# A change to a kernel

A Trainium2 kernel in raw Bass for eight cores. Each change is traced through the code before it is run; then its result is given, and at the end why.

## The inputs

From the reference program:

~~~python
kernel_name = 'mk_dlrm_tower_d1_rec_r8_9e8cac'
~~~

The reference program's inputs, by name, type and shape, before any split over the cores:

~~~text
dense_ctx: float32 [2048, 16]
ids: int32 [2048, 40]
tbl_0: float32 [12500, 32]
tbl_1: float32 [125000, 32]
tbl_2: float32 [12500, 32]
tbl_3: float32 [1250, 32]
tbl_4: float32 [125000, 32]
tbl_5: float32 [1250, 32]
tbl_6: float32 [1000, 32]
tbl_7: float32 [1250, 32]
tbl_8: float32 [1000, 32]
tbl_9: float32 [1250, 32]
tbl_10: float32 [1000, 32]
tbl_11: float32 [1000, 32]
tbl_12: float32 [1000, 32]
tbl_13: float32 [125000, 32]
tbl_14: float32 [125000, 32]
tbl_15: float32 [1000, 32]
tbl_16: float32 [12500, 32]
tbl_17: float32 [12500, 32]
tbl_18: float32 [1250, 32]
tbl_19: float32 [1000, 32]
tbl_20: float32 [12500, 32]
tbl_21: float32 [1000, 32]
tbl_22: float32 [1000, 32]
tbl_23: float32 [1000, 32]
tbl_24: float32 [125000, 32]
tbl_25: float32 [1000, 32]
tbl_26: float32 [12500, 32]
tbl_27: float32 [12500, 32]
tbl_28: float32 [125000, 32]
tbl_29: float32 [12500, 32]
tbl_30: float32 [12500, 32]
tbl_31: float32 [1000, 32]
tbl_32: float32 [1250, 32]
tbl_33: float32 [1000, 32]
tbl_34: float32 [12500, 32]
tbl_35: float32 [12500, 32]
tbl_36: float32 [1000, 32]
tbl_37: float32 [1000, 32]
tbl_38: float32 [12500, 32]
tbl_39: float32 [1000, 32]
W_top1: float32 [32, 512]
b_top1: float32 [512]
W_top2: float32 [512, 256]
b_top2: float32 [256]
W_top3: float32 [256, 1]
L0_rec_W: float32 [780, 32, 32]
L0_rec_dense_w: float32 [780, 16]
L0_rec_dense_b: float32 [16]
L0_rec_gamma: float32 [16]
L0_rec_beta: float32 [16]
~~~

## The kernel

This version passes the check below.

~~~python
from contextlib import ExitStack
import concourse.bass as bass
from concourse import mybir
F32 = mybir.dt.float32
F32R = mybir.dt.float32r
I32 = mybir.dt.int32
U16 = mybir.dt.uint16
ALU = mybir.AluOpType
ACT = mybir.ActivationFunctionType
CORES = 8
P = 128
BATCH = 2048
NB = BATCH // CORES
BT = NB // P
FIELDS = 40
E = 32
D = 16
LN_EPS = 0.001
HID1, HID2 = 512, 256
M1, M2 = HID1 // P, HID2 // P
CF = P // E
CHUNKS = FIELDS // CF
BATCHES = [(J, Is) for J in range(CHUNKS) for Is in [(I, I + 1) if I < J else (I,) for I in range(0, J + 1, 2)]]
OPS = [(J, [(r, I) for r in rs for I in Is if CF * I + r < CF * J + CF - 1]) for J, Is in BATCHES for rs in ((0, 1), (2, 3))]
NO, N_BATCH = len(OPS), len(BATCHES)
FIRST_BATCH = [min(b for b in range(N_BATCH) if BATCHES[b][0] == J) for J in range(CHUNKS)]
UNIT0 = [sum(len(us) for _, us in OPS[:o]) for o in range(NO)]
NU = sum(len(us) for _, us in OPS)
W_BLOCK0 = [J * (J + 1) // 2 for J in range(CHUNKS + 1)]
T_RING, PROD_RING, RED_LAG = 3, 6, 2
def tile_of(o, n):
    return (n + len(OPS[o - 1][1]) * (o % 2)) % CF
TILE_UNITS = [[UNIT0[o] + n for o in range(NO) for n in range(len(OPS[o][1])) if tile_of(o, n) == tile]
              for tile in range(CF)]
FIELDS_1000 = [6, 8, 10, 11, 12, 15, 19, 21, 22, 23, 25, 31, 33, 36, 37, 39]
FIELDS_1250 = [3, 5, 7, 9, 18, 32]
GATHER_FIELDS = [f for f in range(FIELDS) if f not in FIELDS_1000 + FIELDS_1250]
HOT_CHUNKS = (0, 2, 3, 6, 8, 9)
HOT_K = {0: 8, 2: 8, 3: 8, 6: 8, 8: 10, 9: 10}
HOT_N = {0: 4, 2: 4, 3: 4, 6: 4, 8: 4, 9: 2}
ONES = [(J, k) for J in HOT_CHUNKS for k in range(HOT_K[J])]
ONES_RING = 12
DVE_HOT = (0, 2)
ACT_HOT = (3, 6, 8, 9)
ROW_BLOCKS = 10
GATHER_CHUNKS = (1, 4, 5, 7, 9)
GATHER_C0 = {1: 0, 4: 0, 5: 0, 7: 0, 9: 2}
ORDER = (FIELDS_1000[0:4] + GATHER_FIELDS[0:4] + FIELDS_1000[4:12] + GATHER_FIELDS[4:12] + FIELDS_1000[12:16]
         + GATHER_FIELDS[12:16] + FIELDS_1250 + GATHER_FIELDS[16:18])
TBL0 = {J: sum(HOT_N[i] * HOT_K[i] for i in HOT_CHUNKS if i < J) for J in HOT_CHUNKS}
TBL_BLOCKS = sum(HOT_N[i] * HOT_K[i] for i in HOT_CHUNKS)
W_CHUNKS = [0, 3, 5, 7, 8, CHUNKS]
W_PARTS = [(W_BLOCK0[a], W_BLOCK0[b]) for a, b in zip(W_CHUNKS, W_CHUNKS[1:])]
DW_CHUNKS = [0, 4, 6, 8, CHUNKS]
DW_PARTS = [(UNIT0[2 * FIRST_BATCH[a]], UNIT0[2 * FIRST_BATCH[b]] if b < CHUNKS else NU)
            for a, b in zip(DW_CHUNKS, DW_CHUNKS[1:])]
LOADS = [
    ('idx', 0), ('row_no', 0), ('ids', 0), ('ids', 3), ('table', 0), ('ident', 0), ('w', 0), ('ids', 2), ('table', 2),
    ('dw', 0), ('table', 3), ('w', 1), ('ids', 6), ('w', 2), ('dw', 1), ('table', 6), ('ids', 8), ('w', 3), ('table', 8),
    ('dw', 2), ('ids', 9), ('table', 9), ('w', 4), ('const', 0), ('dw', 3),
]
_PAIRS = [('ones', q) for q, (J, k) in enumerate(ONES) if J in ACT_HOT and k % 2 == 0]
ACT_STEPS = (_PAIRS[0:2] + [('copy', 0), ('copy', 1)] + _PAIRS[2:3] + [('copy', 2)] + _PAIRS[3:4] + [('copy', 3)]
             + _PAIRS[4:5] + [('copy', 4)] + _PAIRS[5:7] + [('copy', 5)] + _PAIRS[7:8] + [('copy', 6)]
             + _PAIRS[8:11] + [('copy', 7)] + _PAIRS[11:13] + [('copy', 8)] + _PAIRS[13:18] + [('copy', 9)])
PE_AFTER = {FIRST_BATCH[J] - 1: J for J in range(1, CHUNKS)}
WARM_START, WARM_NORM = 34, 3
ADD_BEFORE = 1
def dlrm_tower(nc, dram, y_out):
    with ExitStack() as stack:
        def sb(name, shape, dt=F32):
            return stack.enter_context(nc.sbuf_tensor(name, shape, dt))
        def psum(name, shape):
            return stack.enter_context(nc.psum_tensor(name, shape, F32))
        def sem(name):
            return stack.enter_context(nc.semaphore(name))
        t_ps = psum("t_ps", [P, T_RING, 2, 2, NB])
        h_ps = psum("h_ps", [P, 512])
        plain_ps = psum("plain_ps", [P, 2, NB])
        w = sb("w", [P, W_BLOCK0[CHUNKS], P])
        dw = sb("dw", [P, NU * D])
        idx = sb("idx", [P, len(GATHER_FIELDS) * BT], I32)
        x_rows = sb("x_rows", [P, len(GATHER_CHUNKS), BT, P])
        hot_ids = sb("hot_ids", [P, len(HOT_CHUNKS), CF * NB], U16)
        row_no = sb("row_no", [P, 2, ROW_BLOCKS])
        hot_tbl = sb("hot_tbl", [P, TBL_BLOCKS, E])
        hot_ones = sb("hot_ones", [P, ONES_RING, CF, NB])
        one = sb("one", [P, 1])
        x_cols = sb("x_cols", [P, CHUNKS, NB])
        prod = sb("prod", [P, PROD_RING, CF, NB])
        ident = sb("ident", [P, P])
        warm = sb("warm", [P, NB], F32R)
        h_sb = sb("h_sb", [P, NB])
        sel_sb = sb("sel_sb", [P, D])
        sel_t = sb("sel_t", [D, P])
        centre = sb("centre", [D, D])
        sel_c = sb("sel_c", [P, D])
        stats = sb("stats", [P, BT, 6])
        mv = sb("mv", [P, BT, 2])
        eps = sb("eps", [P, 1])
        std = sb("std", [P, BT])
        inv = sb("inv", [P, BT])
        no_use = sb("no_use", [P, 1])
        scaled = sb("scaled", [D, NB])
        normed = sb("normed", [D, NB])
        gamma_sb = sb("gamma_sb", [D, 1])
        beta_sb = sb("beta_sb", [D, 1])
        cat_t = sb("cat_t", [2 * D, NB])
        a1 = sb("a1", [P, M1, NB])
        a2 = sb("a2", [P, M2, NB])
        y_sb = sb("y_sb", [1, NB])
        w1_sb = sb("w1_sb", [2 * D, HID1])
        b1_sb = sb("b1_sb", [P, M1])
        w2_sb = sb("w2_sb", [P, M1, HID2])
        b2_sb = sb("b2_sb", [P, M2])
        w3_sb = sb("w3_sb", [P, M2])
        s_ids = sem("s_ids")
        s_ident_in = sem("s_ident_in")
        s_dw = [sem(f"s_dw{n}") for n in range(len(DW_PARTS))]
        s_const = sem("s_const")
        s_row_no = sem("s_row_no")
        s_hot_ids = {J: sem(f"s_hot_ids{J}") for J in HOT_CHUNKS}
        s_hot_tbl = {J: sem(f"s_hot_tbl{J}") for J in HOT_CHUNKS}
        s_ones_dve = sem("s_ones_dve")
        s_ones_act = sem("s_ones_act")
        s_far = sem("s_far")
        s_one = sem("s_one")
        s_picked = sem("s_picked")
        s_w = [sem(f"s_w{n}") for n in range(len(W_PARTS))]
        s_x = {J: sem(f"s_x{J}") for J in GATHER_CHUNKS}
        s_warm = sem("s_warm")
        s_plain = sem("s_plain")
        s_cols = sem("s_cols")
        s_t = sem("s_t")
        s_prod = sem("s_prod")
        s_red = sem("s_red")
        s_ones = sem("s_ones")
        s_h = sem("s_h")
        s_z = sem("s_z")
        s_eps = sem("s_eps")
        s_stats = sem("s_stats")
        s_var = sem("s_var")
        s_inv = sem("s_inv")
        s_beta = sem("s_beta")
        s_centre = sem("s_centre")
        s_sel_c = sem("s_sel_c")
        s_centred = sem("s_centred")
        s_scaled = sem("s_scaled")
        s_inv_cols = sem("s_inv_cols")
        s_normed = sem("s_normed")
        s_std = sem("s_std")
        s_h1 = sem("s_h1")
        s_a1 = sem("s_a1")
        s_h2 = sem("s_h2")
        s_a2 = sem("s_a2")
        s_yps = sem("s_yps")
        s_y = sem("s_y")
        s_out = sem("s_out")
        CONSTS = [(sel_sb[:], "sel"), (sel_t[:], "sel_t"), (centre[:], "centre"), (gamma_sb[:], "gamma"),
                  (beta_sb[:], "beta"), (cat_t[D:2 * D, :], "ctx_in"), (w1_sb[:], "w1"), (b1_sb[:], "b1"), (w2_sb[:], "w2"),
                  (b2_sb[:], "b2"), (w3_sb[:], "w3")]
        N_CONST = len(CONSTS)
        GATHERED = {J: 16 * BT * (CF - GATHER_C0[J]) for J in GATHER_CHUNKS}
        def slots_of(o):
            n = len(OPS[o][1])
            if len(BATCHES[o // 2][1]) == 1:
                return t_ps[:, o % T_RING, 0:n, 0, :]
            return t_ps[:, o % T_RING].rearrange("p n s b -> p (n s) b")[:, 0:n, :]
        t_banks = t_ps[:].rearrange("p o n s b -> p (o n) (s b)")
        z_ps = plain_ps[:, 0, 0:BT * D].rearrange("p (t d) -> p t d", d=D)
        sel_c_ps = plain_ps[:, 1, 0:D]
        centred_ps = t_banks[0:D, 0, 0:NB]
        inv_ps = t_banks[0:D, 1, 0:NB]
        h1_ps = [t_banks[:, 2 + m, 0:NB] for m in range(M1)]
        h2_ps = [[t_banks[:, 0, 0:P], t_banks[:, 1, 0:P]], [h_ps[:, 0:P], plain_ps[:, 0, 0:P]]]
        y_ps = [t_banks[0:1, 2, 0:P], t_banks[0:1, 3, 0:P]]
        block = stack.enter_context(nc.Block())
        @block.sync
        def _(sp):
            for step, n in LOADS:
                if step == 'ids':
                    h, cols = HOT_CHUNKS.index(n), HOT_N[n] * NB
                    sp.dma_start(hot_ids[:, h, 0:cols],
                                 dram["hot_ids"][h:h + 1, 0:cols].to_broadcast([P, cols])).then_inc(s_hot_ids[n], 16)
                elif step == 'row_no':
                    sp.dma_start(row_no[:].rearrange("p s k -> p (s k)"), dram["row_no"]).then_inc(s_row_no, 16)
                elif step == 'ident':
                    sp.dma_start(ident[:, :], dram["ident"]).then_inc(s_ident_in, 16)
                elif step == 'idx':
                    sp.dma_start(idx[:, :], dram["ids_in"]).then_inc(s_ids, 16)
                elif step == 'table':
                    b0, b1 = TBL0[n], TBL0[n] + HOT_N[n] * HOT_K[n]
                    sp.dma_start(hot_tbl[:, b0:b1, :].rearrange("p b e -> p (b e)"),
                                 dram["hot_tables"][:, b0 * E:b1 * E]).then_inc(s_hot_tbl[n], 16)
                elif step == 'w':
                    g0, g1 = W_PARTS[n]
                    sp.dma_start(w[:, g0:g1, :].rearrange("p g c -> p (g c)"), dram["w"][:, g0 * P:g1 * P]).then_inc(s_w[n], 16)
                elif step == 'dw':
                    cols = slice(DW_PARTS[n][0] * D, DW_PARTS[n][1] * D)
                    sp.dma_start(dw[:, cols], dram["dw"][:, cols]).then_inc(s_dw[n], 16)
                else:
                    for dst, src in CONSTS:
                        sp.dma_start(dst, dram[src]).then_inc(s_const, 16)
            sp.wait_ge(s_y, BT)
            sp.dma_start(y_out, y_sb[:, :]).then_inc(s_out, 16)
            sp.wait_ge(s_out, 16)
        @block.gpsimd
        def _(pool):
            pool.wait_ge(s_ids, 16)
            at = -1
            for n, J in enumerate(GATHER_CHUNKS):
                for t in range(BT):
                    for c in range(GATHER_C0[J], CF):
                        at += 1
                        pool.indirect_dma_start(
                            x_rows[:, n, t, E * c:E * c + E], None, dram[f"tbl_{ORDER[CF * J + c]}"],
                            bass.IndirectOffsetOnAxis(ap=idx[:, at:at + 1], axis=0),
                        ).then_inc(s_x[J], 16)
        @block.scalar
        def _(act):
            def copy_y(t):
                act.wait_ge(s_yps, t + 1)
                nc.scalar.activation(y_sb[:, t * P:t * P + P], y_ps[t], ACT.Copy).then_inc(s_y, 1)
            act.wait_ge(s_row_no, 16)
            act.wait_ge(s_one, 1)
            pairs = 0
            for step, n in ACT_STEPS:
                if step == 'copy':
                    if n in GATHER_CHUNKS:
                        act.wait_ge(s_plain, sum(J in GATHER_CHUNKS for J in range(n + 1)))
                    else:
                        act.wait_ge(s_picked, ONES.index((n, HOT_K[n] - 1)) + 1)
                    nc.scalar.activation(x_cols[:, n, :], plain_ps[:, 0, :], ACT.Copy).then_inc(s_cols, 1)
                    continue
                J, k0 = ONES[n]
                cols = HOT_N[J] * NB
                if k0 == 0:
                    act.wait_ge(s_hot_ids[J], 16)
                slot = n % ONES_RING
                act.wait_ge(s_picked, n + 2 - ONES_RING)
                for k in (k0, k0 + 1):
                    last = nc.scalar.activation(hot_ones[:, slot + k - k0].rearrange("p c b -> p (c b)")[:, 0:cols],
                                                hot_ids[:, HOT_CHUNKS.index(J), 0:cols], ACT.Abs, bias=row_no[:, 1, k:k + 1])
                last.then_inc(s_far, 1)
                pairs += 1
                act.wait_ge(s_far, pairs)
                both = hot_ones[:, slot:slot + 2].rearrange("p s c b -> p s (c b)")[:, :, 0:cols]
                nc.scalar.activation(both, both, ACT.Relu, bias=one[:, 0:1], scale=-1.0).then_inc(s_ones_act, 1)
            act.wait_ge(s_const, 16 * N_CONST)
            act.wait_ge(s_eps, 1)
            nc.scalar.activation(no_use[:, :], eps[:, :], ACT.Sqrt)
            nc.scalar.activation(cat_t[0:D, :], beta_sb[:, :].to_broadcast([D, NB]), ACT.Copy).then_inc(s_beta, 1)
            act.wait_ge(s_centre, 1)
            nc.scalar.activation(sel_c[:, :], sel_c_ps, ACT.Copy).then_inc(s_sel_c, 1)
            act.wait_ge(s_red, NO)
            nc.scalar.activation(h_sb[:, :], h_ps[:, 0:NB], ACT.Copy).then_inc(s_h, 1)
            act.wait_ge(s_var, 1)
            nc.scalar.activation(std[:, :], mv[:, :, 1], ACT.Sqrt, bias=eps[:, :]).then_inc(s_std, 1)
            for m in range(M1):
                act.wait_ge(s_h1, m + 1)
                nc.scalar.activation(a1[:, m, :], h1_ps[m], ACT.Relu, bias=b1_sb[:, m:m + 1]).then_inc(s_a1, 1)
            for t in range(BT):
                rows = slice(t * P, t * P + P)
                for m in range(M2):
                    act.wait_ge(s_h2, M2 * t + m + 1)
                    nc.scalar.activation(a2[:, m, rows], h2_ps[t][m], ACT.Relu, bias=b2_sb[:, m:m + 1]).then_inc(s_a2, 1)
                if t:
                    copy_y(t - 1)
            copy_y(BT - 1)
        @block.vector
        def _(dve):
            nc.vector.memset(warm[:, :].bitcast(F32), 1.0).then_inc(s_warm, 1)
            nc.vector.memset(h_ps[:, 0:NB], 1.0).then_inc(s_ones, 1)
            nc.vector.memset(one[:, :], 1.0).then_inc(s_one, 1)
            nc.vector.memset(eps[:, :], LN_EPS).then_inc(s_eps, 1)
            dve.wait_ge(s_row_no, 16)
            for q, (J, k) in enumerate(ONES):
                if J not in DVE_HOT:
                    continue
                if k == 0:
                    dve.wait_ge(s_hot_ids[J], 16)
                if q >= ONES_RING:
                    dve.wait_ge(s_picked, q + 1 - ONES_RING)
                nc.vector.tensor_scalar(hot_ones[:, q % ONES_RING].rearrange("p c b -> p (c b)"),
                                        hot_ids[:, HOT_CHUNKS.index(J), :], row_no[:, 0, k:k + 1], None,
                                        ALU.is_equal).then_inc(s_ones_dve, 1)
            for o, (J, units) in enumerate(OPS):
                n = len(units)
                if o == 2 * FIRST_BATCH[J]:
                    dve.wait_ge(s_cols, J + 1)
                dve.wait_ge(s_t, o + 1)
                if o >= PROD_RING:
                    dve.wait_ge(s_red, o + 1 - PROD_RING)
                xj = x_cols[:, J, :].rearrange("p (u b) -> p u b", u=1).to_broadcast([P, n, NB])
                nc.vector.tensor_tensor(prod[:, o % PROD_RING, 0:n, :], slots_of(o), xj, ALU.mult).then_inc(s_prod, 1)
            dve.wait_ge(s_z, 1)
            for t in range(BT):
                last = nc.vector.bn_stats(stats[:, t, :], z_ps[:, t, :])
            last.then_inc(s_stats, 1)
            dve.wait_ge(s_stats, 1)
            for t in range(BT):
                last = nc.vector.bn_aggr(mv[:, t, :], stats[:, t, :])
            last.then_inc(s_var, 1)
            dve.wait_ge(s_const, 16 * N_CONST)
            dve.wait_ge(s_centred, 1)
            nc.vector.tensor_scalar(scaled[:, :], centred_ps, gamma_sb[:, 0:1], None, ALU.mult).then_inc(s_scaled, 1)
            dve.wait_ge(s_std, 1)
            nc.vector.reciprocal(inv[:, :], std[:, :]).then_inc(s_inv, 1)
            dve.wait_ge(s_scaled, 1)
            dve.wait_ge(s_inv_cols, 1)
            nc.vector.tensor_tensor(normed[:, :], inv_ps, scaled[:, :], ALU.mult).then_inc(s_normed, 1)
        @block.tensor
        def _(pe):
            def keep_up(n, spare):
                for _ in range(n):
                    nc.tensor.matmul(spare, warm[:, 0:P], warm[:, :], start=True, stop=True)
            def bring(J):
                if J:
                    pe.wait_ge(s_cols, J)
                if J in HOT_CHUNKS:
                    pe.wait_ge(s_hot_tbl[J], 16)
                    for k in range(HOT_K[J]):
                        q = ONES.index((J, k))
                        if J in DVE_HOT:
                            pe.wait_ge(s_ones_dve, sum(i in DVE_HOT for i, _ in ONES[:q + 1]))
                        elif k % 2 == 0:
                            pe.wait_ge(s_ones_act, sum(i in ACT_HOT for i, _ in ONES[:q + 2]) // 2)
                        for c in range(HOT_N[J]):
                            last = nc.tensor.matmul(plain_ps[E * c:E * c + E, 0, :], hot_tbl[:, TBL0[J] + c * HOT_K[J] + k, :],
                                                    hot_ones[:, q % ONES_RING, c, :], start=(k == 0),
                                                    stop=(k == HOT_K[J] - 1), tile_position=(0, E * c))
                        last.then_inc(s_picked, 1)
                if J in GATHER_CHUNKS:
                    if J == GATHER_CHUNKS[0]:
                        pe.wait_ge(s_ident_in, 16)
                    pe.wait_ge(s_x[J], GATHERED[J])
                    c0 = E * GATHER_C0[J]
                    for t in range(BT):
                        last = nc.tensor.matmul(plain_ps[c0:P, 0, t * P:t * P + P], x_rows[:, GATHER_CHUNKS.index(J), t, c0:P],
                                                ident[:, :], start=True, stop=True, tile_position=(0, c0))
                    last.then_inc(s_plain, 1)
            def interact(b):
                J, Is = BATCHES[b]
                pair = (2 * b, 2 * b + 1)
                for n, (first, _) in enumerate(W_PARTS):
                    if b == FIRST_BATCH[J] and W_BLOCK0[J] == first:
                        pe.wait_ge(s_w[n], 16)
                if J in Is:
                    pe.wait_ge(s_cols, J + 1)
                if pair[1] >= T_RING:
                    pe.wait_ge(s_prod, pair[1] + 1 - T_RING)
                for slot, I in enumerate(Is):
                    for o in pair:
                        mine = [r for r, of in OPS[o][1] if of == I]
                        for r in mine:
                            rows = slice(E * r, E * r + E)
                            last = nc.tensor.matmul(t_ps[:, o % T_RING, r % 2, slot, :], w[rows, W_BLOCK0[J] + I, :],
                                                    x_cols[rows, I, :], start=True, stop=True, tile_position=(E * r, 0))
                        if slot == len(Is) - 1:
                            last.then_inc(s_t, 1)
            def reduce(o):
                pe.wait_ge(s_prod, o + 1)
                if o == 0:
                    pe.wait_ge(s_ones, 1)
                for part, (first, _) in enumerate(DW_PARTS):
                    if UNIT0[o] == first:
                        pe.wait_ge(s_dw[part], 16)
                for n in range(len(OPS[o][1])):
                    u, tile = UNIT0[o] + n, tile_of(o, n)
                    last = nc.tensor.matmul(h_ps[E * tile:E * tile + D, 0:NB], dw[:, u * D:u * D + D],
                                            prod[:, o % PROD_RING, n, :], start=(u == TILE_UNITS[tile][0]),
                                            stop=(u == TILE_UNITS[tile][-1]), tile_position=(0, E * tile))
                last.then_inc(s_red, 1)
            pe.wait_ge(s_warm, 1)
            keep_up(WARM_START, plain_ps[:, 1, :])
            for b in range(N_BATCH):
                if b == 0:
                    bring(0)
                interact(b)
                if b in PE_AFTER:
                    bring(PE_AFTER[b])
                if b >= RED_LAG:
                    reduce(2 * (b - RED_LAG))
                    reduce(2 * (b - RED_LAG) + 1)
            pe.wait_ge(s_const, 16 * N_CONST)
            pe.wait_ge(s_cols, CHUNKS)
            nc.tensor.matmul(sel_c_ps, sel_t[:, :], centre[:, :], start=True, stop=True).then_inc(s_centre, 1)
            for o in range(2 * (N_BATCH - RED_LAG), NO):
                reduce(o)
            def output(t):
                for m in range(M2):
                    pe.wait_ge(s_a2, M2 * t + m + 1)
                    last = nc.tensor.matmul(y_ps[t], w3_sb[:, m:m + 1], a2[:, m, t * P:t * P + P],
                                            start=(m == 0), stop=(m == M2 - 1))
                last.then_inc(s_yps, 1)
            def add_inputs(m):
                nc.tensor.matmul(h1_ps[m], w1_sb[:, m * P:m * P + P], cat_t[:, :], start=True, stop=False)
            pe.wait_ge(s_beta, 1)
            for m in range(ADD_BEFORE):
                add_inputs(m)
            pe.wait_ge(s_sel_c, 1)
            pe.wait_ge(s_h, 1)
            for t in range(BT):
                last = nc.tensor.matmul(z_ps[:, t, :], h_sb[:, t * P:t * P + P], sel_sb[:, :], start=True, stop=True)
            last.then_inc(s_z, 1)
            nc.tensor.matmul(centred_ps, sel_c[:, :], h_sb[:, :], start=True, stop=True).then_inc(s_centred, 1)
            for m in range(ADD_BEFORE, M1):
                add_inputs(m)
            pe.wait_ge(s_inv, 1)
            for t in range(BT):
                last = nc.tensor.matmul(inv_ps[:, t * P:t * P + P], inv[:, t:t + 1].to_broadcast([P, D]), ident[:, :],
                                        start=True, stop=True)
            last.then_inc(s_inv_cols, 1)
            keep_up(WARM_NORM, h_ps[:, NB:2 * NB])
            pe.wait_ge(s_normed, 1)
            for m in range(M1):
                nc.tensor.matmul(h1_ps[m], w1_sb[0:D, m * P:m * P + P], normed[:, :],
                                 start=False, stop=True).then_inc(s_h1, 1)
            for t in range(BT):
                rows = slice(t * P, t * P + P)
                for q in range(M1):
                    if t == 0:
                        pe.wait_ge(s_a1, q + 1)
                    for m in range(M2):
                        last = nc.tensor.matmul(h2_ps[t][m], w2_sb[:, q, m * P:m * P + P], a1[:, q, rows],
                                                start=(q == 0), stop=(q == M1 - 1))
                        if q == M1 - 1:
                            last.then_inc(s_h2, 1)
                if t:
                    output(t - 1)
            output(BT - 1)
def kernel(**inputs):
    import numpy as np
    from concourse.bass_utils import run_bass_kernel_spmd
    nc = bass.Bass("TRN2", target_bir_lowering=False)
    x = {n: np.ascontiguousarray(a) for n, a in inputs.items()}
    hot_fields = {J: ORDER[CF * J:CF * J + HOT_N[J]] for J in HOT_CHUNKS}
    assert all(x[f"tbl_{f}"].shape[0] <= P * HOT_K[J] for J in HOT_CHUNKS for f in hot_fields[J])
    ids = x["ids"][:, ORDER].reshape(CORES, BT, P, CHUNKS, CF)
    low = np.ascontiguousarray(ids).view(np.uint16)[..., 0::2]
    low = low.reshape(CORES, BT, P, CHUNKS, CF)
    hot_ids = low[:, :, :, list(HOT_CHUNKS)].transpose(0, 3, 4, 1, 2).reshape(CORES, len(HOT_CHUNKS), CF * NB)
    gathered = [ids[:, t, :, J, c] for J in GATHER_CHUNKS for t in range(BT) for c in range(GATHER_C0[J], CF)]
    ids = np.stack(gathered, axis=-1)
    ctx = x["dense_ctx"].reshape(CORES, NB, D).transpose(0, 2, 1)
    pair = {}
    for i in range(FIELDS):
        for j in range(i + 1, FIELDS):
            pair[i, j] = len(pair)
    w = np.zeros((CF, E, W_BLOCK0[CHUNKS], CF, E), np.float32)
    dw_units = np.zeros((CF, NU, D), np.float32)
    for o, (J, units) in enumerate(OPS):
        for n, (r, I) in enumerate(units):
            for c in range(CF):
                if CF * I + r < CF * J + c:
                    a, b = ORDER[CF * I + r], ORDER[CF * J + c]
                    p = pair[min(a, b), max(a, b)]
                    w[r, :, W_BLOCK0[J] + I, c] = x["L0_rec_W"][p] if a < b else x["L0_rec_W"][p].T
                    dw_units[c, UNIT0[o] + n] = x["L0_rec_dense_w"][p]
    dw = np.repeat(dw_units.reshape(CF, NU * D), E, axis=0)
    hot_tables = np.zeros((TBL_BLOCKS, P, E), np.float32)
    for J in HOT_CHUNKS:
        for c, f in enumerate(hot_fields[J]):
            rows = np.zeros((HOT_K[J] * P, E), np.float32)
            rows[:x[f"tbl_{f}"].shape[0]] = x[f"tbl_{f}"]
            b0 = TBL0[J] + c * HOT_K[J]
            hot_tables[b0:b0 + HOT_K[J]] = rows.reshape(HOT_K[J], P, E)
    hot_tables = hot_tables.transpose(1, 0, 2).reshape(P, TBL_BLOCKS * E)
    row_no = np.arange(P * ROW_BLOCKS, dtype=np.float32).reshape(ROW_BLOCKS, P).T
    row_no = np.concatenate([row_no, -row_no], axis=1)
    sel = np.zeros((P, D), np.float32)
    for r in range(CF):
        sel[E * r:E * r + D] = np.eye(D, dtype=np.float32)
    sel[D] = x["L0_rec_dense_b"]
    centre = (np.eye(D) - 1 / D).astype(np.float32)
    shared = {
        **{f"tbl_{f}": x[f"tbl_{f}"] for f in GATHER_FIELDS}, "hot_tables": hot_tables,
        "w": w.reshape(P, -1), "dw": dw, "sel": sel, "sel_t": sel.T, "centre": centre, "row_no": row_no,
        "gamma": x["L0_rec_gamma"].reshape(D, 1), "beta": x["L0_rec_beta"].reshape(D, 1),
        "w1": x["W_top1"], "b1": x["b_top1"].reshape(M1, P).T,
        "w2": x["W_top2"].reshape(M1, P, HID2).transpose(1, 0, 2), "b2": x["b_top2"].reshape(M2, P).T,
        "w3": x["W_top3"].reshape(M2, P).T, "ident": np.eye(P, dtype=np.float32),
    }
    shared = {n: np.ascontiguousarray(a) for n, a in shared.items()}
    by_core = [{**shared, "ids_in": np.ascontiguousarray(ids[c]),
                "hot_ids": np.ascontiguousarray(hot_ids[c]), "ctx_in": np.ascontiguousarray(ctx[c])}
               for c in range(CORES)]
    dram = {n: nc.dram_tensor(f"{n}_dram", a.shape, mybir.dt.from_np(a.dtype), kind="ExternalInput").ap()
            for n, a in by_core[0].items()}
    y = nc.dram_tensor("y", (1, NB), F32, kind="ExternalOutput").ap()
    dlrm_tower(nc, dram, y)
    r = run_bass_kernel_spmd(nc, [{f"{n}_dram": a for n, a in arrays.items()} for arrays in by_core],
                             core_ids=list(range(CORES)))
    return np.concatenate([r.results[c]["y"].reshape(NB, 1) for c in range(CORES)])
~~~

## The check

Each version is built for the chip and then run in the instruction-level simulator with its race detector on. The run must end, and the outputs must be finite and agree with the reference within bounds. A version can fail by a data race, a semaphore race, a deadlock, NaN or inf, wrong values, a read of memory that it has not written, or a refusal by the build. The simulator fills memory that was never written with NaN and refuses most reads of bytes that still belong to an earlier tile.

## Change 1, to the kernel above

~~~diff
--- before.py
+++ after.py
@@ -64,6 +64,7 @@
              + _PAIRS[4:5] + [('copy', 4)] + _PAIRS[5:7] + [('copy', 5)] + _PAIRS[7:8] + [('copy', 6)]
              + _PAIRS[8:11] + [('copy', 7)] + _PAIRS[11:13] + [('copy', 8)] + _PAIRS[13:18] + [('copy', 9)])
 PE_AFTER = {FIRST_BATCH[J] - 1: J for J in range(1, CHUNKS)}
+PACE = 1536
 WARM_START, WARM_NORM = 34, 3
 ADD_BEFORE = 1
 def dlrm_tower(nc, dram, y_out):
@@ -101,6 +102,7 @@
         std = sb("std", [P, BT])
         inv = sb("inv", [P, BT])
         no_use = sb("no_use", [P, 1])
+        no_use_cols = sb("no_use_cols", [P, PACE])
         scaled = sb("scaled", [D, NB])
         normed = sb("normed", [D, NB])
         gamma_sb = sb("gamma_sb", [D, 1])
@@ -125,6 +127,7 @@
         s_ones_act = sem("s_ones_act")
         s_far = sem("s_far")
         s_one = sem("s_one")
+        s_set = sem("s_set")
         s_picked = sem("s_picked")
         s_w = [sem(f"s_w{n}") for n in range(len(W_PARTS))]
         s_x = {J: sem(f"s_x{J}") for J in GATHER_CHUNKS}
@@ -216,6 +219,10 @@
                             x_rows[:, n, t, E * c:E * c + E], None, dram[f"tbl_{ORDER[CF * J + c]}"],
                             bass.IndirectOffsetOnAxis(ap=idx[:, at:at + 1], axis=0),
                         ).then_inc(s_x[J], 16)
+                        if at < len(GATHER_FIELDS) * BT - 1:
+                            if at:
+                                pool.wait_ge(s_set, at)
+                            nc.gpsimd.memset(no_use_cols[:, :], 1.0).then_inc(s_set, 1)
         @block.scalar
         def _(act):
             def copy_y(t):
~~~

### Trace

1. The hunks. `PACE = 1536` is a new constant. `no_use_cols` is a new SBUF buffer [128, 1536] fp32, 6144 bytes per partition. `s_set` is a new semaphore. In the Pool block, after each `indirect_dma_start`, there is now a guarded `pool.wait_ge(s_set, at)` and a `nc.gpsimd.memset(no_use_cols[:, :], 1.0).then_inc(s_set, 1)`.

2. Does SBUF still hold everything? `W_BLOCK0[10]` = 55, so `w` takes 28160 bytes. NU = 4·55 − 10 = 210, so `dw` takes 13440. `x_rows` is 5120, `hot_ids` 12288, and `hot_tbl` is 188 blocks, 24064. `hot_ones` is 49152, `x_cols` 10240, `prod` 24576. `a1`, `a2`, `w1_sb` and `w2_sb` are 4096 + 2048 + 2048 + 4096 = 12288. `warm`, `h_sb`, `scaled`, `normed`, `cat_t` and `y_sb` are 6144. `ident` and `sel_t` are 1024. The small ones come to roughly 550. The sum is about 187,000 bytes, and with 6144 more about 193,200. The Trainium skill's SBUF page gives about 208 KiB (212,992 bytes) usable, so nearly 20 KB remain and padding cannot consume it.

3. Is there room for one more semaphore? The kernel's list counts several dozen, including those made per chunk and per part, against 256 in hardware. This fits by a wide margin.

4. Is the memset legal? It runs on GpSimd, writes fp32 into SBUF on 128 partitions, takes a constant, and has no PSUM operand. `no_use_cols[:, :]` covers exactly its shape. Legal.

5. The loop's values of `at`. It starts at −1 and is incremented before each gather. GATHER_FIELDS has 40 − 16 − 6 = 18 entries, and the chunks give BT·(4+4+4+4+2) = 36 gathers, `at` 0 to 35. The guard `at < len(GATHER_FIELDS) * BT - 1` is `at < 35`, so memsets follow gathers 0 to 34: 35 memsets.

6. Can the Pool wait for ever? At `at` = 0 the inner `if at:` is false; the memset issues and raises `s_set` to 1 when done. At 1 the wait is for 1, met by that memset. At 17 the wait is for 17, and memsets 0 to 16 have issued before it. At 34 the wait is for 34, with 34 memsets before it. Each wait needs only increments from instructions already issued on the same queue, and those depend on nothing later. At 35 there is neither wait nor memset. No cycle arises.

7. Do successive memsets race on `no_use_cols`? All write the same bytes. The Trainium skill's GPSIMD page warns that consecutive Pool instructions are no barrier between Q7 cores. Here memset n starts only after `s_set >= n`, which counts all n earlier memsets complete, so each write-after-write is ordered even under that warning. Memset 34 has no successor.

8. Is any wait on `s_set` ambiguous? Its only incrementer is the memset, by 1. When the wait for `at` is executed, exactly `at` increments have been issued and the next is issued after the wait. Only the full set meets it. No clear exists and no other engine waits on it.

9. Who else touches `no_use_cols`? No line reads it, so unwritten bytes are not an issue. The gathers write `x_rows` and read `idx`, and neither overlaps it. The similarly named `no_use` is a separate tensor, written by the ScalarE Sqrt from `eps`.

10. Gathers may still be in flight while a memset runs. Must they be ordered? They touch disjoint bytes. Their increments go to `s_x[J]`, where PE waits for `GATHERED[J]`: 16·2·4 = 128 for chunks 1, 4, 5, 7 and 16·2·2 = 64 for chunk 9, the full totals. The memset adds nothing to these semaphores.

11. The gathers are now issued later. Can a consumer get ahead? `bring(1)` waits for `s_x[1]` at 128 before reading `x_rows`; the ScalarE copy waits on `s_plain`; DVE waits on `s_cols` and `s_t`. `bring(J)` waits `s_cols >= J` before rewriting `plain_ps`, so ScalarE has finished reading that bank. Delay propagates through waits and leaves no order resting on time.

12. Do Pool memsets disturb VectorE? The skill describes the shared port pair as an exclusive lock: a two-port DVE op or descriptor generation may stall until it is released. That costs time only. No DVE operand or semaphore changed.

13. Weighing: no fault was met. The riskiest new access is the repeated write to `no_use_cols` across eight unordered cores, closed by `pool.wait_ge(s_set, at)`. Real data paths are unaltered, so the version is expected to pass, with pacing of the gathers as the only effect.

Verdict before the run: it passes the check (chance of passing: 96 in 100).

### Result

The version passed the check. It also gave the right result on a Trainium2 chip.

## Why change 1 passed

A near version failed with a data race:

~~~text
RaceCondition: Single-core race (core 0)
READ(no_use_cols) without proper synchronization with prior op WRITE(no_use_cols) which is Pool instruction #5, but this READ is only synchronized with Pool instructions through #4.
Prior Instruction I-86 :  PL Memset out=[dt.float32@no_use_cols_set:[[512, 128], [1, 512]]] mode=Const constant=1065353216 
Current Instruction I-90 :  PL TensorTensor out=[dt.float32@no_use_cols_set:[[512, 128], [1, 512]]] in=[dt.float32@no_use_cols_set:[[512, 128], [1, 512]], dt.float32@no_use_cols_set:[[512, 128], [1, 512]]] op=AluOpType.mult 
~~~

From that version to this one:

~~~diff
--- before.py
+++ after.py
@@ -65,5 +65,5 @@
              + _PAIRS[8:11] + [('copy', 7)] + _PAIRS[11:13] + [('copy', 8)] + _PAIRS[13:18] + [('copy', 9)])
 PE_AFTER = {FIRST_BATCH[J] - 1: J for J in range(1, CHUNKS)}
-PACE = 512
+PACE = 1536
 WARM_START, WARM_NORM = 34, 3
 ADD_BEFORE = 1
@@ -128,4 +128,5 @@
         s_far = sem("s_far")
         s_one = sem("s_one")
+        s_set = sem("s_set")
         s_picked = sem("s_picked")
         s_w = [sem(f"s_w{n}") for n in range(len(W_PARTS))]
@@ -209,5 +210,4 @@
         @block.gpsimd
         def _(pool):
-            nc.gpsimd.memset(no_use_cols[:, :], 1.0)
             pool.wait_ge(s_ids, 16)
             at = -1
@@ -221,5 +221,7 @@
                         ).then_inc(s_x[J], 16)
                         if at < len(GATHER_FIELDS) * BT - 1:
-                            nc.gpsimd.tensor_tensor(no_use_cols[:, :], no_use_cols[:, :], no_use_cols[:, :], ALU.mult)
+                            if at:
+                                pool.wait_ge(s_set, at)
+                            nc.gpsimd.memset(no_use_cols[:, :], 1.0).then_inc(s_set, 1)
         @block.scalar
         def _(act):
~~~

The riskiest access is the repeated Pool write of all of `no_use_cols`. From the second memset on, `pool.wait_ge(s_set, at)` precedes it. At `at` = 1 it waits for 1, and at `at` = 34 for 34. Each memset adds 1 on completion, so every earlier write has landed. The last gather, `at` = 35, has neither wait nor memset, so no wait lacks its increment.

The near version had `nc.gpsimd.memset(no_use_cols[:, :], 1.0)` at the top with no increment, then a `tensor_tensor` reading and rewriting the buffer after each gather but the last. Its message pairs that memset (I-86, Pool instruction #5) with the TensorTensor (I-90), whose read is synchronized only through #4. Queue order on Pool did not count as completion. The message states that rule for this pair. The GPSIMD page supports it for partitions written by a different Q7 core. Here both operands cover the same 128 partitions from the same start, so each core reads its own share, and the detector asks for more than that page's measured hazard. The passing version drops the read and makes each rewrite wait on `s_set`. Rewriting without that wait was not run.

The trace in hindsight. Step 7 decided it: the memset at `at` waits for a count that holds all earlier memsets. Steps 5 and 6 support it with 36 gathers, 35 memsets and a last wait for 34. The SBUF sum in step 2 recounts to about 187,000 bytes, then about 193,200 with the 6144 added, below 212,992. Step 9 holds: no printed line reads `no_use_cols`. The pass settles the doubts over space, the legality of the Pool memset and a hang on `s_set` for the simulator, and the chip run gave the right result too. The trace's "under that warning" is cautious: equal operands keep each core on its own partitions.

To carry over. When a change adds repeated Pool instructions that write one scratch buffer, check that each later one comes behind a wait or an explicit drain that covers the completion of all earlier ones, and that the last wait's count is reached.
